# Bias-table completion semaphores per producing engine, and GpSimd's first attention step reordered

A Trainium2 kernel in raw Bass, reviewed for correctness before it was run.

## The reference

~~~python
import numpy as np
import jax
import jax.numpy as jnp
def _softmax(x, axis=-1):
    return jax.nn.softmax(x, axis=axis)
def _gelu(x):
    return jax.nn.gelu(x, approximate=True)
def _silu(x):
    return jax.nn.silu(x)
def _sigmoid(x):
    return jax.nn.sigmoid(x)
def _layernorm(x, axis=-1, eps=1e-05):
    m = jnp.mean(x, axis=axis, keepdims=True)
    v = jnp.var(x, axis=axis, keepdims=True)
    return (x - m) / jnp.sqrt(v + eps)
def _scatter_add(tgt, idx, src, axis=0):
    return tgt.at[idx].add(src)
def _segment_sum(src, seg, n):
    return jax.ops.segment_sum(src, seg, n)
kernel_name = 'mk_adaln_d1_jaxref_r8_ed8d82'
def setup_inputs(seed: int=0):
    np.random.seed(seed)
    _w = jnp.asarray
    def _L0_attn_setup():
        import math
        import jax, jax.numpy as jnp
        import numpy as np
        B, T, E, H = (2, 256, 256, 16)
        D = E // H
        def _alibi_slopes(n):
            start = 2.0 ** (-2.0 ** (-(math.log2(n) - 3)))
            return np.array([start * start ** i for i in range(n)], dtype=np.float32)
        key = jax.random.key(seed)
        ks = jax.random.split(key, 5)
        w_scale = 0.02
        return {'x': jax.random.normal(ks[0], (B, T, E), dtype=jnp.float32), 'Wq': jax.random.normal(ks[1], (E, E), dtype=jnp.float32) * w_scale, 'bq': jnp.zeros((E,), jnp.float32), 'Wk': jax.random.normal(ks[2], (E, E), dtype=jnp.float32) * w_scale, 'bk': jnp.zeros((E,), jnp.float32), 'Wv': jax.random.normal(ks[3], (E, E), dtype=jnp.float32) * w_scale, 'bv': jnp.zeros((E,), jnp.float32), 'Wo': jax.random.normal(ks[4], (E, E), dtype=jnp.float32) * w_scale, 'bo': jnp.zeros((E,), jnp.float32), 'slopes': jnp.asarray(_alibi_slopes(H))}
    _L0_attn_in = _L0_attn_setup()
    def _L0_ffn_setup():
        import jax, jax.numpy as jnp
        import numpy as np
        TOP_K = 4
        NUM_EXPERTS = 16
        key = jax.random.key(seed)
        ks = jax.random.split(key, 6)
        B, S, H, I, E = (2, 128, 256, 224, NUM_EXPERTS)
        return {'x': jax.random.normal(ks[0], (B, S, H), dtype=jnp.float32), 'router_w': jax.random.normal(ks[1], (E, H), dtype=jnp.float32) * 0.02, 'expert_bias': jnp.zeros((E,), dtype=jnp.float32), 'gate_proj': jax.random.normal(ks[2], (E, H, I), dtype=jnp.float32) * 0.02, 'up_proj': jax.random.normal(ks[3], (E, H, I), dtype=jnp.float32) * 0.02, 'down_proj': jax.random.normal(ks[4], (E, I, H), dtype=jnp.float32) * 0.02}
    _L0_ffn_in = _L0_ffn_setup()
    _L0_c = _w((lambda *s: np.random.randn(*s).astype(np.float32) * 0.05)(1, 256))
    _L0_wmod = _w((lambda *s: np.random.randn(*s).astype(np.float32) * 0.05)(256, 6 * 256) * 256 ** (-0.5))
    _d = {'L0_attn_x': _L0_attn_in['x'], 'L0_attn_Wq': _L0_attn_in['Wq'], 'L0_attn_bq': _L0_attn_in['bq'], 'L0_attn_Wk': _L0_attn_in['Wk'], 'L0_attn_bk': _L0_attn_in['bk'], 'L0_attn_Wv': _L0_attn_in['Wv'], 'L0_attn_bv': _L0_attn_in['bv'], 'L0_attn_Wo': _L0_attn_in['Wo'], 'L0_attn_bo': _L0_attn_in['bo'], 'L0_attn_slopes': _L0_attn_in['slopes'], 'L0_ffn_router_w': _L0_ffn_in['router_w'], 'L0_ffn_expert_bias': _L0_ffn_in['expert_bias'], 'L0_ffn_gate_proj': _L0_ffn_in['gate_proj'], 'L0_ffn_up_proj': _L0_ffn_in['up_proj'], 'L0_ffn_down_proj': _L0_ffn_in['down_proj'], 'L0_c': _L0_c, 'L0_wmod': _L0_wmod}
    _x0 = _d['L0_attn_x']
    _d['L0_attn_x'] = jax.random.normal(jax.random.fold_in(jax.random.key(seed), 1), (1, 1024, 256), dtype=_x0.dtype)
    del _x0
    return _d
def reference(L0_attn_x, L0_attn_Wq, L0_attn_bq, L0_attn_Wk, L0_attn_bk, L0_attn_Wv, L0_attn_bv, L0_attn_Wo, L0_attn_bo, L0_attn_slopes, L0_ffn_router_w, L0_ffn_expert_bias, L0_ffn_gate_proj, L0_ffn_up_proj, L0_ffn_down_proj, L0_c, L0_wmod):
    def _L0_attn_ref(x, Wq, bq, Wk, bk, Wv, bv, Wo, bo, slopes):
        import math
        import jax, jax.numpy as jnp
        import numpy as np
        B, T, E, H = (2, 256, 256, 16)
        D = E // H
        def _alibi_slopes(n):
            start = 2.0 ** (-2.0 ** (-(math.log2(n) - 3)))
            return np.array([start * start ** i for i in range(n)], dtype=np.float32)
        b, t, e = x.shape
        h, d = (H, e // H)
        scaling = d ** (-0.5)
        q = (jnp.einsum('bte,fe->btf', x, Wq) + bq) * scaling
        k = jnp.einsum('bte,fe->btf', x, Wk) + bk
        v = jnp.einsum('bte,fe->btf', x, Wv) + bv
        q = q.reshape(b, t, h, d)
        k = k.reshape(b, t, h, d)
        v = v.reshape(b, t, h, d)
        scores = jnp.einsum('bihd,bjhd->bhij', q, k)
        pos = jnp.arange(t)
        alibi = -jnp.abs(pos[None, :] - pos[:, None]).astype(scores.dtype)
        scores = scores + slopes[:, None, None] * alibi
        probs = jax.nn.softmax(scores.astype(jnp.float32), axis=-1).astype(scores.dtype)
        out = jnp.einsum('bhij,bjhd->bihd', probs, v).reshape(b, t, e)
        return jnp.einsum('bte,fe->btf', out, Wo) + bo
    def _L0_ffn_ref(x, router_w, expert_bias, gate_proj, up_proj, down_proj):
        import jax, jax.numpy as jnp
        import numpy as np
        TOP_K = 4
        NUM_EXPERTS = 16
        logits = jnp.einsum('bsh,eh->bse', x, router_w) + expert_bias
        scores = jax.nn.softmax(logits, axis=-1)
        top_w, top_idx = jax.lax.top_k(scores, TOP_K)
        top_w = top_w / jnp.sum(top_w, axis=-1, keepdims=True)
        g = jnp.einsum('bsh,khe->bske', x, gate_proj)
        u = jnp.einsum('bsh,khe->bske', x, up_proj)
        act = jax.nn.silu(g) * u
        out = jnp.einsum('bske,keh->bskh', act, down_proj)
        sel = jnp.take_along_axis(out, top_idx[..., None], axis=2)
        return jnp.sum(sel * top_w[..., None], axis=2)
    x = L0_attn_x
    mod = (_silu(L0_c) @ L0_wmod).reshape(L0_c.shape[0], 6, 1, -1)
    sa, ca, ga, sb, cb, gb = (mod[:, 0], mod[:, 1], mod[:, 2], mod[:, 3], mod[:, 4], mod[:, 5])
    ga = (2 * (ga >= 0) - 1) * jnp.maximum(jnp.abs(ga), 0.25)
    gb = (2 * (gb >= 0) - 1) * jnp.maximum(jnp.abs(gb), 0.25)
    h = _layernorm(x, axis=-1) * (1 + ca) + sa
    x = x + ga * _L0_attn_ref(h, L0_attn_Wq, L0_attn_bq, L0_attn_Wk, L0_attn_bk, L0_attn_Wv, L0_attn_bv, L0_attn_Wo, L0_attn_bo, L0_attn_slopes)
    h = _layernorm(x, axis=-1) * (1 + cb) + sb
    x = x + gb * _L0_ffn_ref(h, L0_ffn_router_w, L0_ffn_expert_bias, L0_ffn_gate_proj, L0_ffn_up_proj, L0_ffn_down_proj)
    return x
_drawn_inputs = setup_inputs
def setup_inputs(seed=0):
    import zlib
    import numpy as np
    out = dict(_drawn_inputs(seed))
    spreads = {'L0_attn_bq': (0.0, 0.8),
     'L0_attn_bk': (0.0, 0.8),
     'L0_attn_bv': (0.0, 0.8),
     'L0_attn_bo': (0.0, 0.331),
     'L0_ffn_expert_bias': (0.0, 0.8)}
    factors = {'L0_attn_Wq': 8.0,
     'L0_attn_Wk': 8.0,
     'L0_attn_Wv': 8.0,
     'L0_attn_Wo': 6.051,
     'L0_attn_slopes': 8.0,
     'L0_ffn_router_w': 8.0,
     'L0_ffn_gate_proj': 8.0,
     'L0_ffn_up_proj': 8.0,
     'L0_ffn_down_proj': 8.0}
    for name, (base, spread) in spreads.items():
        noise = np.random.default_rng([zlib.crc32(name.encode()), seed]).standard_normal(out[name].shape)
        drawn = base * np.exp(spread * noise) if base else spread * noise
        out[name] = jnp.asarray(drawn.astype(out[name].dtype))
    for name, factor in factors.items():
        out[name] = (out[name] * factor).astype(out[name].dtype)
    return out
~~~

## The kernel before

This version passed the check below.

Parts that the change does not touch are left out, as marked.

~~~python
from contextlib import ExitStack
import numpy as np
import concourse.bass as bass
from concourse import mybir
F32 = mybir.dt.float32
BF16 = mybir.dt.bfloat16
U32 = mybir.dt.uint32
I32 = mybir.dt.int32
ALU = mybir.AluOpType
ACT = mybir.ActivationFunctionType
AX_X = mybir.AxisListType.X
P = 128
T = 1024
NT = T // P
E = 256
KE = E // P
H = 16
D = E // H
VW = D + 1
CH = 512
NCH = T // CH
TC = CH // P
LN_EPS = 1e-5
GATE_MIN = 0.25
HT = P // D
Q_PARTS = (0, 1, 2, 0, 1, 0)
K_PARTS = (0, 0, 0, 1, 1, 2)
R_QK = 6 * D
R_AL = 6 * TC
R_M = 3
R_ALL = R_QK + R_AL + R_M
W_DIST = T + (NT - 1) * P
DIST0 = (NT - 1) * P
SLOTS = 4
NX = 16
TOPK = 4
INTER = 224
IH = INTER // 2
NTAB = 48
MAX_TILES = (T * TOPK + NX * (P - 1)) // P
def host_constants():
# ... lines 42 to 57 left out
    return {
# ... lines 59 to 65 left out
        "route": np.concatenate([merge] + [np.broadcast_to(r, (P, r.shape[-1])) for r in (
            np.arange(NX), P * np.arange(NT), np.arange(NTAB), np.arange(P),
            1 + T * np.arange(TOPK)[None, None, :] + P * np.arange(NT)[None, :, None] + np.arange(P)[:, None, None])
            for r in [np.asarray(r).reshape(-1 if np.ndim(r) == 1 else P, *([] if np.ndim(r) == 1 else [-1]))]],
            1).astype(np.float32),
    }
def on_partitions(ap, n):
    return bass.AP(ap.tensor, ap.offset, [[0, n]] + [list(a) for a in ap.ap])
def adaln_block(nc, a, out):
    with ExitStack() as ctx:
        def sb(name, shape, dt=F32):
            return ctx.enter_context(nc.sbuf_tensor(name, shape, dt))
        def sem(name):
            return ctx.enter_context(nc.semaphore(name))
        def dram(name, shape, dt):
            return nc.dram_tensor(name, shape, dt, kind="Internal").ap()
# ... lines 82 to 91 left out
        def carver(flat):
            used = [0]
            def carve(shape, dt=F32):
                n = int(np.prod(shape[1:])) * (1 if dt in (F32, U32, I32) else 2) // (1 if dt in (F32, U32, I32) else 4)
                v = flat[0:shape[0], used[0]:used[0] + n]
                used[0] += n
                assert used[0] <= flat.shape[1]
                v = v if dt == F32 else v.bitcast(dt)
                names = "abcdef"[:len(shape) - 1]
                return v.rearrange(f"p ({' '.join(names)}) -> p {' '.join(names)}",
                                   **{c: m for c, m in zip(names[1:], shape[2:])}) if len(shape) > 2 else v
            return carve
        early = carver(flat_gu)
# ... lines 105 to 130 left out
        rwT = sb("rwT", [P, KE, NX])
        slopes = sb("slopes", [P, H])
        slope_hc = sb("slope_hc", [P, 1])
        ident = sb("ident", [P, P])
# ... lines 135 to 209 left out
        ps = ctx.enter_context(nc.psum_tensor("ps", [P, 8, CH], F32))
# ... lines 211 to 217 left out
        wmod_in = [sem("wmod_in0"), sem("wmod_in1")]
        w_in = [sem(f"w_in{w}") for w in range(4)]
        ident_in = sem("ident_in")
        consts_in = sem("consts_in")
        dist_in = sem("dist_in")
        al_in = sem("al_in")
        sign_in = sem("sign_in")
        slopes_in = sem("slopes_in")
        router_in = sem("router_in")
        rows_in = sem("rows_in")
        silu_done = sem("silu_done")
        bc_done = sem("bc_done")
        var_done = sem("var_done")
        std_done = sem("std_done")
        xh_done = sem("xh_done")
        pe_group = sem("pe_group")
        dve_evac = sem("dve_evac")
        act_evac = sem("act_evac")
        mod_done = sem("mod_done")
        dve_chain = sem("dve_chain")
        q_bias_done = sem("q_bias_done")
        preload = sem("preload")
        sign_done = sem("sign_done")
        pool_chain = sem("pool_chain")
        raw_mod = sem("raw_mod")
        qk_first = sem("qk_first")
        qk_rest = sem("qk_rest")
        qk_second = sem("qk_second")
        qk_split = sem("qk_split")
        qk_stored = [sem(f"qk_stored{n}") for n in range(3)]
        al_done = sem("al_done")
        al_stored = sem("al_stored")
        v_done = sem("v_done")
        st_in = [sem(f"st_in{s}") for s in range(SLOTS)]
        al_ld = [sem(f"al_ld{s}") for s in range(SLOTS)]
        v_init = sem("v_init")
        slope_cp = sem("slope_cp")
        bias_t_done = sem("bias_t_done")
        bias_p_done = sem("bias_p_done")
        bias_d_done = sem("bias_d_done")
        v_staged = sem("v_staged")
        max_ready = sem("max_ready")
        max_used = sem("max_used")
        negm_done = sem("negm_done")
        mT_ready = sem("mT_ready")
        m_chain = sem("m_chain")
        m_evac = sem("m_evac")
        m_stored = sem("m_stored")
        m_in = sem("m_in")
        st_ready = sem("st_ready")
        exp_done = sem("exp_done")
        pv_done = sem("pv_done")
        o_evac = sem("o_evac")
        ot_ready = sem("ot_ready")
        ot_recip = sem("ot_recip")
        ot_used = sem("ot_used")
        settled = sem("settled")
        fin = sem("fin")
        late_in = sem("late_in")
        wo_done = sem("wo_done")
        xg_done = sem("xg_done")
        w_stage = sem("w_stage")
        w_done = sem("w_done")
        attT_ready = sem("attT_ready")
        attT_evac = sem("attT_evac")
        y1_ready = sem("y1_ready")
        x2_done = sem("x2_done")
        var2_done = sem("var2_done")
        std2_done = sem("std2_done")
        xn_done = sem("xn_done")
        xn_stored = sem("xn_stored")
        xnT_ready = sem("xnT_ready")
        xnT_evac = sem("xnT_evac")
        logits_ready = sem("logits_ready")
        top_shift = sem("top_shift")
        top_exp = sem("top_exp")
        mask_done = sem("mask_done")
# ... lines 295 to 318 left out
        N_GROUPS = 23
# ... lines 320 to 323 left out
        def wait_emptied(eng, group):
            s = dve_evac if emptied_by[group] == "dve" else act_evac
            eng.wait_ge(s, count(group, emptied_by[group]))
        def settle(eng):
            eng.sem_inc(settled, 1)
        def at(i, c, per=SLOTS, k=1):
            return k * (4 * i + c)
        def is0(i):
            return isinstance(i, int) and i == 0
        def steps(eng, step):
# ... lines 334 to 354 left out
        def _(sp):
# ... lines 356 to 374 left out
            def store_qk(n):
                f, first, last = ((0, 0, 2), (0, 2, HT), (1, 0, HT))[n]
                p0, p1 = D * first, D * last
                for w, rows in enumerate((q_rows, k_rows)):
                    sp.wait_ge(qk_split, 4 * f + 2 * w + 2)
                    g = 0
                    for k in (3, 2, 1):
                        src = (qk_part[p0:p1, w, f, 0:k, :] if w == 0 else
                               qk_part[p0:p1, w, f, 3 - k:4 - k, :].broadcast_to([p1 - p0, k, T]))
                        sp.dma_start(rows[g:g + k, P * f + p0:P * f + p1, :].rearrange("g r t -> r g t"),
                                     src).then_inc(qk_stored[n], 16)
                        g += k
            def load_qk(i, c):
                s, h = c % SLOTS, at(i, c)
                sp.dma_start(q_st[0:R_QK, s, :], q_rows[:, bass.ds(h * D, D), :]).then_inc(st_in[s], 16)
                for ch in range(NCH):
                    sp.dma_start(k_st[0:R_QK, ch, s, :], k_rows[:, bass.ds(h * D, D), :]).then_inc(st_in[s], 16)
            def load_al(i, c):
                s, h = c % SLOTS, at(i, c)
                for ch in range(NCH):
                    sp.dma_start(k_st[R_QK:R_QK + R_AL, ch, s, :], al_rows[:, bass.ds(h * NT + ch * TC, TC), :]).then_inc(al_ld[s], 16)
            store_qk(0)
            sp.wait_ge(qk_stored[0], 16 * 6)
# ... lines 398 to 407 left out
            def step(i, c):
                _, rows, _, _ = kind(i, c)
                if not isinstance(i, int) or 2 <= 4 * i + c + 3 < H:
                    if not isinstance(i, int) or 4 * i + c >= 1:
                        sp.wait_ge(st_ready, at(i, c, k=NT))
                    load_qk(i, c + 3)
                    load_al(i, c + 3)
                if rows:
# ... lines 416 to 419 left out
                    sp.dma_start(q_st[R_QK + R_AL:R_ALL, g % SLOTS, :],
                                 m_rows[at(i, g)].rearrange("r i x -> r (i x)")).then_inc(m_in, 16)
                if is0(i) and c == 0:
                    store_qk(2)
                    sp.wait_ge(qk_stored[2], 16 * 6)
# ... lines 425 to 437 left out
                sp.wait_ge(acc_done, t + 1)
                sp.dma_start(out[P * t:P * t + P, :], x_sb[:, t, :]).then_inc(out_stored, 16)
            sp.wait_ge(out_stored, 16 * NT)
        @block.scalar
        def _(act):
            act.dma_start(cond[:], a["c"].rearrange("o (k p) -> p (o k)", p=P), allow_slow_non_contiguous=True).then_inc(cond_in, 16)
            wm = a["wmod"].rearrange("(k p) m -> p k m", p=P)
            act.dma_start(wmod[:, :, 0:2 * E], wm[:, :, 0:2 * E]).then_inc(wmod_in[0], 16)
            act.wait_ge(preload, 1)
            act.activation(table_call[:], table_call[:], ACT.Sqrt)
            act.wait_ge(var_done, 1)
            act.activation(std[:], std[:], ACT.Sqrt).then_inc(std_done, 1)
            act.wait_ge(cond_in, 16)
            act.activation(cond_silu[:], cond[:], ACT.Silu).then_inc(silu_done, 1)
            act.wait_ge(mod_done, 1)
            for ch in range(NCH):
                g = XT + KE * ch
                act.wait_ge(pe_group, g + 1)
                act.activation(hT[:, 0, CH * ch:CH * ch + CH], ps[:, bank_of[g], :], ACT.Identity,
                               bias=modc[:, 0, 0:1], scale=modc[:, 1, 0:1]).then_inc(act_evac, 1)
            def evac_qk(n, g, w, f, ch):
                act.wait_ge(pe_group, g + 1)
                if n >= 2:
                    act.wait_ge(qk_rest, n - 1)
                bias = q_bias_s[:, f:f + 1] if w == 0 else qk_bias[:, 1, f:f + 1]
                act.activation(qk_f[:, n % 2], ps[:, bank_of[g], :], ACT.Identity, bias=bias,
                               scale=D ** -0.5 if w == 0 else 1.0).then_inc(act_evac, 1)
                act.wait_ge(act_evac, count(g, "act"))
                act.copy(qk_part[:, w, f, 0, CH * ch:CH * ch + CH], qk_f[:, n % 2]).then_inc(qk_first, 1)
            def second_part(n, w, f, ch):
                act.wait_ge(qk_rest, n + 1)
                act.copy(qk_part[:, w, f, 1, CH * ch:CH * ch + CH], qk_r[:, n % 2]).then_inc(qk_second, 1)
            def make_bias_t(i, c, third):
                if not (isinstance(i, int) and 4 * i + c < 2):
                    act.wait_ge(max_used, at(i, c - 1, k=16))
                settle(act)
                w = W_DIST // 3
                act.activation(bias_t[:, c % 2, w * third:w * third + w], dist[:, w * third:w * third + w], ACT.Identity,
                               scale=slopes[:, bass.ds(at(i, c), 1)]).then_inc(bias_t_done if third < 2 else bias_p_done, 1)
            act.wait_ge(consts_in, 16 * 4)
            act.wait_ge(q_bias_done, 1)
            for n in range(4):
                evac_qk(n, Q0 + n, n // 2, 0, n % 2)
            act.wait_ge(dist_in, 16)
            act.wait_ge(slopes_in, 16)
            for h in range(2):
                for third in range(3):
                    make_bias_t(0, h, third)
            act.activation(table_call[:], table_call[:], ACT.Exp)
            for w in range(2, 4):
                act.wait_ge(pe_group, WV + w - 1)
                act.copy(wT[:, w].rearrange("p k f -> p (k f)"), ps[:, bank_of[WV + w - 2], :]).then_inc(act_evac, 1)
            act.wait_ge(pe_group, MODB + 1)
            act.copy(modc[:, 2:4, :].rearrange("p m k -> p (m k)"), ps[:, bank_of[MODB], 0:2 * KE]).then_inc(raw_mod, 1)
            act.copy(rwT[:].rearrange("p k n -> p (k n)"), ps[:, bank_of[MODB], 32:32 + KE * NX]).then_inc(act_evac, 1)
            act.wait_ge(pe_group, GATE + 1)
            act.copy(gates[:].rearrange("p g e -> p (g e)"), ps[:, bank_of[GATE], :]).then_inc(act_evac, 1)
            for g in range(4):
                act.wait_ge(pe_group, V0 + g + 1)
                act.copy(v_all[:, 2 * g:2 * g + 2, :].rearrange("p t e -> p (t e)"), ps[:, bank_of[V0 + g], :]).then_inc(act_evac, 1)
            for n in range(4, 8):
                evac_qk(n, Q1 + n - 4, (n - 4) // 2, 1, n % 2)
                if n > 4:
                    second_part(n - 1, (n - 5) // 2, 1, (n - 1) % 2)
            second_part(7, 1, 1, 1)
            for third in range(3):
                make_bias_t(0, 2, third)
            def step(i, c):
                _, rows, probabilities, output = kind(i, c)
                for j in range(NT):
                    if probabilities:
                        first = is0(i) and c == 0
                        act.wait_ge(st_ready, at(i, c, k=NT) + j + 1)
                        if not first or j >= 4:
                            act.wait_ge(pv_done, at(i, c, k=4) + (j - 4) // 2 + 1)
                        act.activation(probs[:, j % 4, :], ps_st[j % 2].rearrange("p b n -> p (b n)"),
                                       ACT.Exp).then_inc(exp_done, 1)
                    if output and j == 1:
                        evac_o(i, c - 1)
                    if j in (3, 5) and (not isinstance(i, int) or 0 <= 4 * i + c and 4 * i + c + 3 < H):
                        make_bias_t(i, c + 3, (j - 3) // 2)
                    if rows and j == 4:
                        evac_rows(i, c + 1)
            def evac_o(i, c):
                act.wait_ge(pv_done, at(i, c, k=4) + 4)
                if not (is0(i) and c == 0):
                    act.wait_ge(ot_ready, at(i, c) + 1)
                act.copy(o_sb[:], ps_o).then_inc(o_evac, 1)
            def evac_rows(i, g):
                act.wait_ge(mT_ready, at(i, g) + 1)
                if not (is0(i) and g == 0):
                    act.wait_ge(m_stored, at(i, g, k=16))
                act.copy(m_row[:], ps_misc[0:R_M * NT, 256:256 + P]).then_inc(m_evac, 1)
# ... lines 531 to 541 left out
            for g in range(4):
                hf, k = g // KE, g % KE
                act.wait_ge(xnT_ready, g + 1)
                act.activation(hT[:, k, CH * hf:CH * hf + CH], ps[:, 4 + g, :], ACT.Identity,
                               bias=modc[:, 2, k:k + 1], scale=modc[:, 3, k:k + 1]).then_inc(xnT_evac, 1)
            act.wait_ge(top_shift, 1)
            act.activation(top_e, top_w, ACT.Exp).then_inc(top_exp, 1)
            def tile(i, c):
                k = 4 * i + c if isinstance(i, int) else None
                if k is None or 0 <= k < MAX_TILES:
                    act.wait_ge(gu_ready, at(i, c) + 1)
# ... lines 553 to 560 left out
                if k is None or k + 1 < MAX_TILES:
# ... lines 562 to 564 left out
                    act.activation(xT[:, (c + 1) % 2, 0, :], ps[:, 0, 0:P], ACT.Identity,
                                   bias=modc[:, 2, 0:1], scale=modc[:, 3, 0:1]).then_inc(xT_act, 1)
            tiles(act, tile, -1, MAX_TILES + 1)
        @block.gpsimd
        def _(pool):
            pool.dma_start(al_sign[:], a["alibi_sign"]).then_inc(sign_in, 16)
            pool.dma_start(slope_hc[:], bass.AP(a["slopes"].tensor, a["slopes"].offset, [[1, H], [0, NT], [1, 1]])).then_inc(sign_in, 16)
            pool.dma_start(slopes[:], on_partitions(a["slopes"], P)).then_inc(slopes_in, 16)
            for n, b in enumerate(("bq", "bk")):
                pool.dma_start(qk_bias[:, n, :], a[b].rearrange("(k p) -> p k", p=P), allow_slow_non_contiguous=True).then_inc(consts_in, 16)
# ... lines 575 to 581 left out
            pool.memset(v_st[:, :, :, D:D + 1], 1.0).then_inc(v_init, 1)
            def take_slope(i, c):
                if not (isinstance(i, int) and 4 * i + c < 2):
                    pool.wait_ge(bias_d_done, at(i, c) - 1)
                pool.tensor_copy(slope_now[:, c % 2, :], slopes[:, bass.ds(at(i, c), 1)]).then_inc(slope_cp, 1)
                pool.wait_ge(slope_cp, at(i, c) + 1)
            def make_bias_p(i, c):
                s = c % 2
                w = 2 * W_DIST // 3
                pool.wait_ge(max_used, at(i, c - 1, k=16))
                settle(pool)
                pool.tensor_scalar(bias_t[:, s, w:], dist[:, w:], slope_now[:, s, :], None, ALU.mult).then_inc(bias_p_done, 1)
            def make_bias_d(i, c):
                s = c % 2
                if not isinstance(i, int) or 4 * i + c >= SLOTS:
                    pool.wait_ge(st_ready, at(i, c - 3, k=NT))
                settle(pool)
                pool.tensor_scalar(bias_d[:, c % SLOTS, :], dist[:, DIST0:DIST0 + P], slope_now[:, s, :], None,
                                   ALU.mult).then_inc(bias_d_done, 1)
            def stage_v(i, c):
                if not isinstance(i, int) or 4 * i + c >= 2:
                    pool.wait_ge(pv_done, at(i, c - 1, k=4))
                pool.tensor_copy(v_st[:, c % 2, :, 0:D], v_all[:, :, bass.ds(at(i, c, k=D), D)]).then_inc(v_staged, 1)
            chain = [0]
            def link(ins):
# ... lines 607 to 629 left out
            for h in range(3):
                take_slope(0, h)
                make_bias_d(0, h)
            pool.wait_ge(consts_in, 16 * 4)
            for g in range(4):
                pool.wait_ge(act_evac, count(V0 + g, "act"))
                last = pool.tensor_tensor(v_all[:, 2 * g:2 * g + 2, :], v_all[:, 2 * g:2 * g + 2, :],
                                          v_bias[:].unsqueeze(1).broadcast_to([P, 2, E]), ALU.add)
                last.then_inc(v_done, 1)
            pool.wait_ge(v_init, 2)
            pool.wait_ge(v_done, 4)
            stage_v(0, 0)
            stage_v(0, 1)
            for n in range(4, 8):
                rest_of(n, (n - 4) // 2, 1, n % 2)
                if n > 4:
                    third_part(n - 1, (n - 5) // 2, 1, (n - 1) % 2)
            third_part(7, 1, 1, 1)
            pool.wait_ge(raw_mod, 1)
            pool.tensor_scalar(modc[:, 3, :], modc[:, 3, :], 1.0, None, ALU.add).then_inc(raw_mod, 1)
            pool.wait_ge(act_evac, count(GATE, "act"))
            link(pool.tensor_scalar(gsign[:], gates[:], 0.0, 2.0, ALU.is_ge, ALU.mult))
            link(pool.tensor_scalar(gsign[:], gsign[:], -1.0, None, ALU.add))
            link(pool.tensor_tensor(gabs[:], gates[:], gsign[:], ALU.mult))
            link(pool.tensor_scalar(gabs[:], gabs[:], GATE_MIN, None, ALU.max))
            link(pool.tensor_tensor(gates[:], gabs[:], gsign[:], ALU.mult))
            pool.wait_ge(act_evac, count(WO, "act"))
            pool.tensor_tensor(wo_sb[:], wT[:, 3], gates[:, 0:1, :].broadcast_to([P, KE, E]), ALU.mult).then_inc(wo_done, 1)
            link(pool.tensor_tensor(o_bias[:], o_bias[:], gates[:, 0, :], ALU.mult))
            pool.wait_ge(xh_done, NT)
            pool.tensor_tensor(x_sb[:], x_sb[:], o_bias[:].unsqueeze(1).broadcast_to([P, NT, E]), ALU.add).then_inc(xg_done, 1)
            def load_expert(i, c):
                n = at(i, c)
                for half, name in enumerate(("gate_proj", "up_proj")):
                    pool.dma_start(w_gu[:, bass.ds(n, 1), :, INTER * half:INTER * half + INTER],
                                   a[name][bass.ds(n, 1)].rearrange("x (k p) n -> p x k n", p=P)).then_inc(w_done, 16)
                pool.dma_start(w_dn[0:IH, bass.ds(n, 1), :, :],
                               a["down_proj"][bass.ds(n, 1)].rearrange("x (k p) n -> p x k n", p=IH)).then_inc(w_done, 16)
            def step(i, c):
                static = isinstance(i, int)
                h = 4 * i + c if static else None
                if static and h == 0:
                    for n in range(3):
                        pool.wait_ge(qk_stored[n], 16 * 6)
                    pool.wait_ge(al_stored, 16)
                    pool.wait_ge(wo_done, 1)
                    pool.wait_ge(pe_group, N_GROUPS)
                if not static or 1 <= h and h + 1 < H:
                    stage_v(i, c + 1)
                if not static or 0 <= h and h + 3 < H:
                    take_slope(i, c + 3)
                    make_bias_p(i, c + 3)
                    make_bias_d(i, c + 3)
                if not static or h >= 0:
                    load_expert(i, c)
            steps(pool, step)
            pool.wait_ge(tab_done, 1)
            pool.wait_ge(xn_stored, 32)
            def tile(i, c):
                k = 4 * i + c if isinstance(i, int) else None
                if k is None or 0 <= k + 3 < MAX_TILES:
                    s = (c + 3) % 4
                    if k is None or k + 3 >= 4:
                        pool.wait_ge(xgT_ready, at(i, c + 3) - 3)
                        pool.wait_ge(idx_cp, at(i, c + 3))
                    settle(pool)
                    pool.tensor_copy(idx[:, s, :].unsqueeze(1), tab_i[:, bass.ds(at(i, c + 3), 1), :]).then_inc(idx_cp, 1)
                    pool.wait_ge(idx_cp, at(i, c + 3) + 1)
                    settle(pool)
                    pool.indirect_dma_start(xg[:, s, :], None, xn_rows,
                                            bass.IndirectOffsetOnAxis(ap=idx[:, s, 0:1].bitcast(U32), axis=0),
                                            bounds_check=T - 1, oob_is_err=False).then_inc(gathered[s], 16)
                if k is None or 0 <= k - 3 < MAX_TILES:
                    s = (c - 3) % 4
                    pool.wait_ge(y_evac, at(i, c - 3) + 1)
                    settle(pool)
                    pool.tensor_copy(idx_s[:, s, :].unsqueeze(1), tab_i[:, bass.ds(at(i, c - 3), 1), 1:2]).then_inc(idx_s_cp, 1)
                    pool.wait_ge(idx_s_cp, at(i, c - 3) + 1)
                    settle(pool)
                    pool.indirect_dma_start(z_rows, bass.IndirectOffsetOnAxis(ap=idx_s[:, s, :].bitcast(U32), axis=0),
                                            y_sb[:, s, :], None, bounds_check=TOPK * T - 1,
                                            oob_is_err=False).then_inc(scattered[s], 16)
            tiles(pool, tile, -3, MAX_TILES + 3)
        @block.vector
        def _(dve):
            chain = [0]
            dve.sem_inc(ot_used, 1)
            dve.memset(table_call[:], 1.0).then_inc(preload, 1)
            def link(ins):
                chain[0] += 1
                ins.then_inc(dve_chain, 1)
# ... lines 721 to 738 left out
            dve.wait_ge(sign_in, 32)
            link(dve.tensor_scalar(al_sign[:], al_sign[:], slope_hc[:, 0:1], None, ALU.mult))
            link(dve.tensor_copy(sign_part[:, 0, :], al_sign[:]))
            link(dve.tensor_tensor(al_sign[:], al_sign[:], sign_part[:, 0, :], ALU.subtract))
            link(dve.tensor_copy(sign_part[:, 1, :], al_sign[:]))
            link(dve.tensor_tensor(sign_part[:, 2, :], al_sign[:], sign_part[:, 1, :], ALU.subtract))
            dve.tensor_copy(al_part[:, 3:6, :].rearrange("p g (j n) -> p g j n", n=P),
                            sign_part[:].unsqueeze(3).broadcast_to([P, 3, NT, P])).then_inc(sign_done, 1)
            dve.wait_ge(pe_group, MODA + 1)
            dve.tensor_copy(modc[:, 0:2, :].rearrange("p m k -> p (m k)"), ps[:, bank_of[MODA], 0:2 * KE]).then_inc(dve_evac, 1)
            dve.wait_ge(dve_evac, MODA + 1)
            dve.tensor_scalar(modc[:, 1, :], modc[:, 1, :], 1.0, None, ALU.add).then_inc(mod_done, 1)
            dve.wait_ge(mod_done, 1)
            for ch in range(NCH):
                g = XT + KE * ch + 1
                dve.wait_ge(pe_group, g + 1)
                dve.tensor_scalar(hT[:, 1, CH * ch:CH * ch + CH], ps[:, bank_of[g], :], modc[:, 1, 1:2], modc[:, 0, 1:2],
                                  ALU.mult, ALU.add).then_inc(dve_evac, 1)
            dve.tensor_copy(cond_bc[:], cond_silu[:].unsqueeze(2).broadcast_to([P, KE, P])).then_inc(bc_done, 1)
            dve.tensor_copy(ident_b[:], ident[:])
            dve.wait_ge(consts_in, 16 * 4)
            dve.tensor_scalar(q_bias_s[:], qk_bias[:, 0, :], D ** -0.5, None, ALU.mult).then_inc(q_bias_done, 1)
            for n in range(4):
                w, ch = n // 2, n % 2
                dve.wait_ge(qk_first, n + 1)
                if n >= 2:
                    dve.wait_ge(qk_split, n - 1)
                dve.tensor_tensor(qk_r[:, n % 2], qk_f[:, n % 2], qk_part[:, w, 0, 0, CH * ch:CH * ch + CH],
                                  ALU.subtract).then_inc(qk_rest, 1)
                dve.wait_ge(qk_rest, n + 1)
                dve.tensor_copy(qk_part[:, w, 0, 1, CH * ch:CH * ch + CH], qk_r[:, n % 2]).then_inc(qk_second, 1)
            def step(i, c):
                maxima, rows, _, output = kind(i, c)
                g = c + 2
                for q in range(NT):
                    if maxima:
                        if q == 0:
                            dve.wait_ge(bias_t_done, at(i, g, k=2) + 2)
                            dve.wait_ge(bias_p_done, at(i, g) + 1)
                        for half in range(NCH):
                            n = 2 * q + half
                            dve.wait_ge(max_ready, at(i, g, k=16) + n + 1)
                            settle(dve)
                            off = DIST0 + CH * half - P * q
                            dve.tensor_tensor_reduce(
                                junk[:, half, :], ps_max[half], bias_t[:, g % 2, off:off + CH], 1.0, -3.0e38,
                                ALU.add, ALU.max, mx[:, g % 2, q, half:half + 1]).then_inc(max_used, 1)
                            if rows and n == 0:
                                total_max(i, c + 1)
                            elif rows and n < 5:
                                split_rows(i, c + 1, n - 1)
                    elif rows and q == 0:
                        total_max(i, c + 1)
                        for n in range(4):
                            split_rows(i, c + 1, n)
                    if output and q == 6:
                        normalise(i, c - 1)
            def total_max(i, g):
                dve.wait_ge(max_used, at(i, g, k=16) + 16)
                dve.tensor_reduce(negm[:, g % 2, :], mx[:, g % 2], AX_X, ALU.max, negate=True).then_inc(negm_done, 1)
            def split_rows(i, g, n):
                full, rest, part = negm[:, g % 2, :], m_rest[:], m_part[:, g % 2]
                if n == 0:
                    dve.wait_ge(negm_done, at(i, g) + 1)
                    settle(dve)
                else:
                    dve.wait_ge(m_chain, at(i, g, k=4) + n)
                (dve.tensor_copy(part[:, 0, :], full) if n == 0 else
                 dve.tensor_tensor(rest, full, part[:, 0, :], ALU.subtract) if n == 1 else
                 dve.tensor_copy(part[:, 1, :], rest) if n == 2 else
                 dve.tensor_tensor(part[:, 2, :], rest, part[:, 1, :], ALU.subtract)).then_inc(m_chain, 1)
            def normalise(i, c):
                dve.wait_ge(ot_ready, at(i, c) + 2)
                if not (is0(i) and c == 0):
                    dve.wait_ge(ot_used, at(i, c) + 1)
                dve.reciprocal(rsum[:], ps_ot[:, :, :, D]).then_inc(ot_recip, 1)
                dve.wait_ge(ot_recip, at(i, c) + 1)
                dve.tensor_tensor(attn[:, :, :, bass.ds(at(i, c, k=D), D)].rearrange("p c t d -> p t c d"),
                                  ps_ot[:, :, :, 0:D], rsum[:].unsqueeze(3).broadcast_to([P, TC, NCH, D]),
                                  ALU.mult).then_inc(ot_used, 1)
# ... lines 819 to 903 left out
            def tile(i, c):
                k = 4 * i + c if isinstance(i, int) else None
                if k is None or 0 <= k < MAX_TILES:
                    dve.wait_ge(silu2_done, at(i, c) + 1)
# ... lines 908 to 934 left out
        def _(pe):
# ... lines 936 to 955 left out
            def project_t(g, w, f, ch, k):
                b = group(g) if k == 0 else ps[:, bank_of[g], :]
                ins = pe.matmul(b, wT[:, w, k, f * P:f * P + P], hT[:, k, CH * ch:CH * ch + CH],
                                start=(k == 0), stop=(k == KE - 1))
                if k == KE - 1:
                    ins.then_inc(pe_group, 1)
            def later_group(n):
# ... lines 963 to 970 left out
                elif n == 1:
# ... lines 972 to 977 left out
                    last.then_inc(pe_group, 1)
                else:
                    pe.wait_ge(act_evac, count(WV, "act"))
                    b = group(V0 + n - 2)
# ... lines 982 to 1010 left out
            def step(i, c):
                maxima, rows, probabilities, output = kind(i, c)
                if is0(i) and c == 0:
                    pe.wait_ge(act_evac, count(N_GROUPS - 1, "act"))
                    pe.wait_ge(rows_in, 16 * 2)
                    pe.wait_ge(late_in, 16 * 3)
                for j in range(NT):
                    if maxima:
                        scores(i, c + 2, j, 0)
                    if is0(i) and c == -2:
                        n = j // KE
                        project_t(Q1 + n, n // NCH, 1, n % NCH, j % KE)
# ... lines 1023 to 1038 left out
            def scores(i, c, q, half):
# ... lines 1040 to 1042 left out
                n = 2 * q + half
                if n >= 2 or not (is0(i) and c == 0):
                    pe.wait_ge(max_used, at(i, c, k=16) + n - 1)
                pe.matmul(ps_max[half], q_st[0:R_QK, s, q * P:q * P + P],
                          k_st[0:R_QK, 0, s, CH * half:CH * half + CH], start=True, stop=True).then_inc(max_ready, 1)
            def scores_t(i, c, j):
                s = c % SLOTS
                if j == 0:
                    pe.wait_ge(m_in, at(i, c, k=16) + 16)
                    pe.wait_ge(al_ld[s], 32 * (i + c // SLOTS) + 32)
                    pe.wait_ge(bias_d_done, at(i, c) + 1)
                if j >= 2 or not (is0(i) and c == 0):
                    pe.wait_ge(exp_done, at(i, c, k=NT) + j - 1)
                for ch in range(NCH):
# ... lines 1057 to 1062 left out
            def sum_pv(i, c, pair):
                if pair == 0:
                    pe.wait_ge(v_staged, at(i, c) + 1)
                    if not (is0(i) and c == 0):
                        pe.wait_ge(o_evac, at(i, c))
                pe.wait_ge(exp_done, at(i, c, k=NT) + 2 * pair + 2)
# ... lines 1069 to 1075 left out
            def rows_t(i, g):
                pe.wait_ge(m_chain, at(i, g, k=4) + 4)
                if not (is0(i) and g < 2):
                    pe.wait_ge(ot_used, at(i, g) - 1)
                if is0(i) and g == 0:
                    pe.wait_ge(act_evac, count(Q0, "act"))
                pe.matmul(ps_misc[0:R_M * NT, 256:256 + P], m_part[:, g % 2].rearrange("p r i -> p (r i)"), ident_b[:],
                          start=True, stop=True).then_inc(mT_ready, 1)
            def merge_o(i, c):
                pe.wait_ge(o_evac, at(i, c) + 1)
                if not (is0(i) and c == 0):
                    pe.wait_ge(ot_used, at(i, c) + 1)
                nr = c + 2
                if not (isinstance(i, int) and 4 * i + nr >= H):
                    pe.wait_ge(m_evac, at(i, nr) + 1)
                for t in range(TC):
# ... lines 1092 to 1144 left out
            def expert(i, c):
                return pe.value_load(exp_i[0:1, bass.ds(at(i, c), 1)], min_val=0, max_val=NX - 1)
            def tile(i, c):
                k = 4 * i + c if isinstance(i, int) else None
                if k is None or 0 <= k < MAX_TILES:
                    e = expert(i, c)
# ... lines 1151 to 1154 left out
                    for kk in range(KE):
                        last = pe.matmul(ps[:, 2 + c % 2, 0:2 * INTER], xT[:, c % 2, kk, :],
                                         w_gu[:, bass.ds(e, 1), kk, :].rearrange("p x n -> p (x n)"),
                                         start=(kk == 0), stop=(kk == KE - 1))
                    last.then_inc(gu_ready, 1)
# ... lines 1160 to 1176 left out
                if k is None or 0 <= k - 2 < MAX_TILES:
# ... lines 1178 to 1181 left out
                    for kk in range(2):
                        last = pe.matmul(ps[:, 6 + c % 2, 0:E], hidT[0:IH, c % 2, kk, :],
                                         w_dn[0:IH, bass.ds(e, 1), kk, :].rearrange("p x n -> p (x n)"),
                                         start=(kk == 0), stop=(kk == 1))
                    last.then_inc(y_ready, 1)
            tiles(pe, tile, -1, MAX_TILES + 2)
_INPUTS = {"x": "L0_attn_x", "Wq": "L0_attn_Wq", "Wk": "L0_attn_Wk", "Wv": "L0_attn_Wv", "Wo": "L0_attn_Wo",
           "bq": "L0_attn_bq", "bk": "L0_attn_bk", "bv": "L0_attn_bv", "bo": "L0_attn_bo",
           "slopes": "L0_attn_slopes", "router_w": "L0_ffn_router_w", "expert_bias": "L0_ffn_expert_bias",
           "gate_proj": "L0_ffn_gate_proj", "up_proj": "L0_ffn_up_proj", "down_proj": "L0_ffn_down_proj",
           "c": "L0_c", "wmod": "L0_wmod"}
def kernel(**inputs):
# ... lines 1194 to 1199 left out
    aps = {n: nc.dram_tensor(f"in_{n}", v.shape, mybir.dt.from_np(v.dtype), kind="ExternalInput").ap()
           for n, v in arrays.items()}
    out = nc.dram_tensor("out_0", (T, E), F32, kind="ExternalOutput").ap()
# ... lines 1203 to 1206 left out
~~~

## The change

The last third of each head's ALiBi bias table is written by ScalarE for heads 0 to 2 and by GpSimd from head 3 on. The change gives each producer its own completion semaphore, `bias_a_done` and `bias_p_done`, so that GpSimd need not be held behind ScalarE to keep one shared count meaningful. GpSimd can then build head 3's bias tables before it waits for the early buffers to drain. Those waits now stand directly in front of the expert weight loads they protect.

~~~diff
--- before.py
+++ after.py
@@ -252,8 +252,9 @@
         al_ld = [sem(f"al_ld{s}") for s in range(SLOTS)]
         v_init = sem("v_init")
         slope_cp = sem("slope_cp")
         bias_t_done = sem("bias_t_done")
+        bias_a_done = sem("bias_a_done")
         bias_p_done = sem("bias_p_done")
         bias_d_done = sem("bias_d_done")
         v_staged = sem("v_staged")
         max_ready = sem("max_ready")
@@ -472,9 +473,9 @@
                     act.wait_ge(max_used, at(i, c - 1, k=16))
                 settle(act)
                 w = W_DIST // 3
                 act.activation(bias_t[:, c % 2, w * third:w * third + w], dist[:, w * third:w * third + w], ACT.Identity,
-                               scale=slopes[:, bass.ds(at(i, c), 1)]).then_inc(bias_t_done if third < 2 else bias_p_done, 1)
+                               scale=slopes[:, bass.ds(at(i, c), 1)]).then_inc(bias_t_done if third < 2 else bias_a_done, 1)
             act.wait_ge(consts_in, 16 * 4)
             act.wait_ge(q_bias_done, 1)
             for n in range(4):
                 evac_qk(n, Q0 + n, n // 2, 0, n % 2)
@@ -667,20 +668,20 @@
                                a["down_proj"][bass.ds(n, 1)].rearrange("x (k p) n -> p x k n", p=IH)).then_inc(w_done, 16)
             def step(i, c):
                 static = isinstance(i, int)
                 h = 4 * i + c if static else None
+                if not static or 1 <= h and h + 1 < H:
+                    stage_v(i, c + 1)
+                if not static or 0 <= h and h + 3 < H:
+                    take_slope(i, c + 3)
+                    make_bias_p(i, c + 3)
+                    make_bias_d(i, c + 3)
                 if static and h == 0:
                     for n in range(3):
                         pool.wait_ge(qk_stored[n], 16 * 6)
                     pool.wait_ge(al_stored, 16)
                     pool.wait_ge(wo_done, 1)
                     pool.wait_ge(pe_group, N_GROUPS)
-                if not static or 1 <= h and h + 1 < H:
-                    stage_v(i, c + 1)
-                if not static or 0 <= h and h + 3 < H:
-                    take_slope(i, c + 3)
-                    make_bias_p(i, c + 3)
-                    make_bias_d(i, c + 3)
                 if not static or h >= 0:
                     load_expert(i, c)
             steps(pool, step)
             pool.wait_ge(tab_done, 1)
@@ -773,9 +774,12 @@
                 for q in range(NT):
                     if maxima:
                         if q == 0:
                             dve.wait_ge(bias_t_done, at(i, g, k=2) + 2)
-                            dve.wait_ge(bias_p_done, at(i, g) + 1)
+                            if is0(i):
+                                dve.wait_ge(bias_a_done, g + 1)
+                            else:
+                                dve.wait_ge(bias_p_done, at(i, g) - 2)
                         for half in range(NCH):
                             n = 2 * q + half
                             dve.wait_ge(max_ready, at(i, g, k=16) + n + 1)
                             settle(dve)
~~~

## The check

The check is the build for the chip, then a run in the instruction-level simulator with its race detector on. The run must end, and the outputs must be finite and agree with the reference within bounds. The ways it can end:

A. it passes
B. a data race: two accesses to the same memory (SBUF, PSUM or DRAM) that nothing orders, a PSUM bank conflict among them
C. a semaphore race: a wait that different increments can meet, or an increment or clear that is not ordered with a wait and can change what the wait sees
D. deadlock or hang: instructions wait on each other for ever, whether the build finds the cycle, the simulator stops, or the run times out
E. NaN or inf turns up in an output or on the way
F. wrong values: finite, but they differ from the reference by more than the check allows
G. a read of memory that was never written or still holds another tile's data, or an access out of bounds
H. the build refuses the kernel: no space, an operand or instruction that the hardware rules do not allow, or a check of the builder such as low-precision accumulation
I. the chip stops the program with an error

## The review, before the run

**Semaphore counts (highest risk).**
- ScalarE increments `bias_a_done` only when `third == 2`. That happens in `make_bias_t(0, h, third)` for h = 0, 1 and in `make_bias_t(0, 2, third)`, so the total is 3. Inside steps, ScalarE calls it with `(j - 3) // 2` for j in (3, 5), so third is 0 or 1 and feeds `bias_t_done`.
- GpSimd increments `bias_p_done` once per `make_bias_p(i, c + 3)`, for steps h = 0..12. That covers heads 3..15, total 13.
- VectorE waits `bias_a_done >= g + 1` when `is0(i)`, otherwise `bias_p_done >= at(i, g) - 2`. Head 3 needs 1, head 4 needs 2, head 15 needs 13. Each producer signals in head order, so each count names the right head.

**Which steps have static i = 0 (least trusted place).** The body of `steps` is not shown. If it ran `step(0, 1)` statically, g = 3 would wait for `bias_a_done >= 4` and hang. The visible code argues against this:
- Full-pipeline steps need h - 1 >= 0 and h + 3 < 16. That is h = 1..12, exactly three trips of c = 1..4.
- `dve.sem_inc(ot_used, 1)` primes a count so that `normalise` for head 0 can wait for `at(i, c) + 1` = 1. Because `is0(i) and c == 0` already exempts a static head 0, the priming makes sense only if that step runs with a dynamic i starting at 0.
- `ot_ready` carries the same offset: `normalise` waits for `at(i, c) + 2`.
- `is0` tests `i == 0` as well as `int`, so the static tail appears to use a nonzero i. Its one maxima step, h = 13, is for head 15 and then takes the `bias_p_done` branch.

The static i = 0 steps are therefore c = -2, -1, 0, with g = 0, 1, 2 and waits of 1, 2, 3. These fit the three ScalarE increments.

**Reuse of `bias_t`.**
- GpSimd writes head 3 into slot 1, columns 1280..1919 (`W_DIST` = 1920).
- It first waits `max_used >= 32`, so VectorE has finished reading heads 0 and 1.
- VectorE's head 1 reads followed `bias_a_done >= 2`, so ScalarE's earlier write of the same columns is ordered too.
- ScalarE's head 2 write goes to slot 0, and its head 3 thirds 0 and 1 end at column 1280. Neither overlaps GpSimd's write.

**Work moved ahead of the drain waits.**
- At h = 0, `stage_v` is skipped, so only `take_slope`, `make_bias_p` and `make_bias_d` for head 3 move.
- `slope_now` slot 1 was last read by `make_bias_d(0, 1)`. `take_slope` waits for `bias_d_done >= 2`.
- `bias_d` slot 3 has no earlier user. PE reads it only after `bias_d_done` reaches 4.
- `dist` and `slopes` were already read by GpSimd before the steps for heads 0..2.
- The waits on `qk_stored`, `al_stored`, `wo_done` and `pe_group` still precede `load_expert`, the DMA that overwrites the expert-weight storage. `early = carver(flat_gu)` suggests that storage is shared with early buffers. `bias_t` and `bias_d` stay live while experts load, so they should not be in that region.

**Deadlock from the new order.** GpSimd now waits for `max_used >= 32` before the drain waits. That count comes from VectorE steps -2 and -1, which need GpSimd work issued before `steps`, not `load_expert`. Head 4 in step 1 needs `max_used >= 48`, supplied by VectorE step 0. That step needs `bias_a_done >= 3`, and ScalarE reaches it after `max_used >= 16`. There is no cycle.

**Other checks.**
- One added semaphore: the visible list is about 90, and the hidden lines should leave room for it.
- Dynamic waits with a subtracted constant already exist, such as `at(i, g) - 1` on `ot_used`.
- Arithmetic, shapes, PSUM use and initialisation are unchanged, so values and NaN behaviour stay the same.
- A hidden wait expecting `bias_p_done` to reach 16 would hang. Nothing shown needs one, since VectorE is the reader of `bias_t`.

Chances: A 88%, B 3%, C 1%, D 5%, E 0.5%, F 1%, G 0.5%, H 0.5%, I 0.5%.

Forecast: A.

## The result

The version passed the check.

## An earlier try

An earlier version of this change failed with a semaphore race:

~~~text
SemaphoreRace: Pool (I-1160) increments semaphore 153:bias_p_done from 3 to 4 and is not ordered after DVE (I-1949)'s wait for it >= 3, which can be met by Activation (I-439) (incremented it to 3) and also by this update: on hardware the wait may pass after either.
~~~

From that version to this one:

~~~diff
--- before.py
+++ after.py
@@ -247,18 +247,19 @@
         qk_stored = [sem(f"qk_stored{n}") for n in range(3)]
         al_done = sem("al_done")
         al_stored = sem("al_stored")
         v_done = sem("v_done")
         st_in = [sem(f"st_in{s}") for s in range(SLOTS)]
         al_ld = [sem(f"al_ld{s}") for s in range(SLOTS)]
         v_init = sem("v_init")
         slope_cp = sem("slope_cp")
         bias_t_done = sem("bias_t_done")
+        bias_a_done = sem("bias_a_done")
         bias_p_done = sem("bias_p_done")
         bias_d_done = sem("bias_d_done")
         v_staged = sem("v_staged")
         max_ready = sem("max_ready")
         max_used = sem("max_used")
         negm_done = sem("negm_done")
         mT_ready = sem("mT_ready")
         m_chain = sem("m_chain")
         m_evac = sem("m_evac")
@@ -467,19 +468,19 @@
             def second_part(n, w, f, ch):
                 act.wait_ge(qk_rest, n + 1)
                 act.copy(qk_part[:, w, f, 1, CH * ch:CH * ch + CH], qk_r[:, n % 2]).then_inc(qk_second, 1)
             def make_bias_t(i, c, third):
                 if not (isinstance(i, int) and 4 * i + c < 2):
                     act.wait_ge(max_used, at(i, c - 1, k=16))
                 settle(act)
                 w = W_DIST // 3
                 act.activation(bias_t[:, c % 2, w * third:w * third + w], dist[:, w * third:w * third + w], ACT.Identity,
-                               scale=slopes[:, bass.ds(at(i, c), 1)]).then_inc(bias_t_done if third < 2 else bias_p_done, 1)
+                               scale=slopes[:, bass.ds(at(i, c), 1)]).then_inc(bias_t_done if third < 2 else bias_a_done, 1)
             act.wait_ge(consts_in, 16 * 4)
             act.wait_ge(q_bias_done, 1)
             for n in range(4):
                 evac_qk(n, Q0 + n, n // 2, 0, n % 2)
             act.wait_ge(dist_in, 16)
             act.wait_ge(slopes_in, 16)
             for h in range(2):
                 for third in range(3):
                     make_bias_t(0, h, third)
@@ -768,19 +769,22 @@
                 dve.wait_ge(qk_rest, n + 1)
                 dve.tensor_copy(qk_part[:, w, 0, 1, CH * ch:CH * ch + CH], qk_r[:, n % 2]).then_inc(qk_second, 1)
             def step(i, c):
                 maxima, rows, _, output = kind(i, c)
                 g = c + 2
                 for q in range(NT):
                     if maxima:
                         if q == 0:
                             dve.wait_ge(bias_t_done, at(i, g, k=2) + 2)
-                            dve.wait_ge(bias_p_done, at(i, g) + 1)
+                            if is0(i):
+                                dve.wait_ge(bias_a_done, g + 1)
+                            else:
+                                dve.wait_ge(bias_p_done, at(i, g) - 2)
                         for half in range(NCH):
                             n = 2 * q + half
                             dve.wait_ge(max_ready, at(i, g, k=16) + n + 1)
                             settle(dve)
                             off = DIST0 + CH * half - P * q
                             dve.tensor_tensor_reduce(
                                 junk[:, half, :], ps_max[half], bias_t[:, g % 2, off:off + CH], 1.0, -3.0e38,
                                 ALU.add, ALU.max, mx[:, g % 2, q, half:half + 1]).then_inc(max_used, 1)
                             if rows and n == 0:
~~~

## Which parts matter

Each of these was run through the same check:

- the change without its part at lines 476 to 476 (from `scale=slopes[:, bass.ds(at(i, c), 1)]).then_inc(bias_t_done if third <`) of the kernel before: deadlocked ("DeadlockException: Deadlock detected! / simulate(): machine quiescent with 42 timeline(s) still parked — deadlock: /   core 0 I-103: parked on SemWait { wait: SyncWait { sync_type: semaphore, id: 162, ant_name: Some("m_evac"), wait_mode: sem_ge_imm, wait_value: Some(1), wait_reg: None }, receive_overhead_ns: 0 }")
- the change without its part at lines 777 to 777 (from `dve.wait_ge(bias_p_done, at(i, g) + 1)`) of the kernel before: deadlocked ("DeadlockException: Deadlock detected! / simulate(): machine quiescent with 42 timeline(s) still parked — deadlock: /   core 0 I-103: parked on SemWait { wait: SyncWait { sync_type: semaphore, id: 162, ant_name: Some("m_evac"), wait_mode: sem_ge_imm, wait_value: Some(1), wait_reg: None }, receive_overhead_ns: 0 }")

## Why

**What the split protects.** `bias_t` for head g has two producers of its last third (columns 1280 to 1919). ScalarE writes it for heads 0 to 2, and GpSimd from head 3 on. VectorE reads it in `dve.tensor_tensor_reduce`.

After the change, ScalarE raises only `bias_a_done` for that third, 3 times in all. GpSimd raises only `bias_p_done`, 13 times, for heads 3 to 15. VectorE waits for 1, 2, 3 on the first when `is0(i)`. On the second it waits for `at(i, g) - 2`, which is 1 for head 3 and 13 for head 15. Each semaphore has one producer signalling in head order, so a count can be reached in only one way.

**What the earlier try shows.** The earlier try had the same reorder but kept one shared semaphore, and it failed. VectorE's wait for `>= 3` is head 2's, since `at(0, 2) + 1 = 3`. GpSimd's `make_bias_p(0, 3)` waits only for `max_used` 32, that is, for heads 0 and 1 to be consumed. Nothing there makes it wait for ScalarE's last third of head 2.

GpSimd could therefore supply the third increment. VectorE could then read slot 0 while its last third still held head 0's table. The tool reported that the wait can be met by Activation "and also by this update".

**Why the shared count passed before.** GpSimd's first `make_bias_p` then stood behind the drain waits. The likely ordering edge is `qk_stored[2]`. SP issues `store_qk(2)` in step 0, after loading a row of maxima that VectorE starts once its head 2 wait has passed. Some of the SP lines are left out, so this edge is an inference.

**Both halves of the split are needed.**
- ScalarE's increment reverted: VectorE waits in its first step for `bias_a_done >= 1`, and no instruction raises that semaphore. The run deadlocked.
- VectorE's wait reverted: VectorE's first step (c = -2) waits for `bias_p_done >= 1`. The only increments come from GpSimd, first in its step 0, behind `max_used` 32. Those 32 come from VectorE's steps -2 and -1, behind the stuck wait, so each waits for the other. The run deadlocked.

Both reports name a wait on `m_evac`. That is downstream: `evac_rows` needs `mT_ready`, then `m_chain`, `negm_done` and 16 counts of `max_used`.

**Reuse of `bias_t`.** GpSimd's write for head 3 goes to slot 1. `pool.wait_ge(max_used, at(i, c - 1, k=16))` holds it until VectorE has read head 1 from that slot.

**The moved drain waits.** They still precede `load_expert`, which fills the weight storage. Of the work moved ahead of them at h = 0, `stage_v` is skipped by `1 <= h`. The rest writes `slope_now`, `bias_t` and `bias_d`, each behind its own wait or, for slot 3 of `bias_d`, a first use. Moving `load_expert` ahead as well would drop its protection (not run).

**Offsets.** With `+ 1` in place of `- 2`, head 3 would wait for a fourth GpSimd increment. That one is head 6's, which needs `max_used` 80, and the third already needs 64, while VectorE would stand at 48: a hang. With `- 3`, head 3's wait would be for 0, and its read could precede the write. Neither was run.

**What is not settled.** The body of `steps` is left out. That only c = -2, -1 and 0 compute maxima under a static i = 0 follows from the run ending: a static step with g = 3 would need `bias_a_done` 4, and only 3 come. The two semaphores without the reorder were not run.

## On a chip

No run on a chip is shown, so whether the reorder saves time is open. The Trainium skill's page on SBUF says a VectorE instruction in a 2-port mode and a GpSimd instruction block each other on the shared ports, which can affect the timing of the earlier GpSimd work. That the counts do not depend on arrival order rests on the code: each semaphore has one producer.

## The review in hindsight

The forecast was right. The deciding step was the count per producer: "Each producer signals in head order, so each count names the right head", backed by 3 increments against waits of 1 to 3, and 13 against 1 to 13.

The review also named the right weak point, the hidden body of `steps`. It argued that from visible code: the priming of `ot_used` together with the `is0(i) and c == 0` exemption suggests that the dynamic loop starts at i = 0. The finished run agrees.

Its deadlock trace looked for a cycle through `max_used` 32 and 48 and found none, which also holds. The reverted-wait run shows that this was the place where a cycle could arise.

One real gap remains. The review did not work out what would happen with a shared count under the new GpSimd order. That `make_bias_p` for head 3 itself waits only for `max_used` 32, with no wait on ScalarE's last third of head 2, was visible in `make_bias_p` and `make_bias_t`. Saying so would have shown that the reorder could not keep the shared count as it stood. The verdict did not depend on it.

## What to carry to other kernels

When work that raises a semaphore is moved ahead of other waits, check whether a second engine raises the same semaphore. A wait that was safe through the old waits can then be met by the wrong engine's increment, as the earlier try showed. When a count is split per producer, move the increments and the waits together and recompute each offset from that producer's first trip: reverting either side alone deadlocked.
